# A change to a kernel

A Trainium2 kernel in raw Bass. Each change is traced through the code before it is run; then its result is given, and at the end why.

## The inputs

The reference program's inputs, by name, type and shape:

~~~text
x: float32 [2, 1024, 256]
cond_1024: float32 [2, 256]
L0_cond_w_q: float32 [256, 256]
L0_cond_b_q: float32 [256]
L0_cond_w_k: float32 [256, 256]
L0_cond_b_k: float32 [256]
L0_cond_w_v: float32 [256, 256]
L0_cond_b_v: float32 [256]
L0_cond_w_o: float32 [256, 256]
L0_cond_b_o: float32 [256]
L0_cond_w_f1: float32 [256, 1024]
L0_cond_b_f1: float32 [1024]
L0_cond_w_f2: float32 [1024, 256]
L0_cond_b_f2: float32 [256]
L0_cond_w_ada: float32 [256, 1536]
L0_cond_b_ada: float32 [1536]
~~~

## The kernel

This version passes the check below. Parts that the changes do not touch are left out, as marked.

~~~python
import math
from contextlib import ExitStack
import numpy as np
import concourse.bass as bass
from concourse import mybir
F32 = mybir.dt.float32
F16 = mybir.dt.float16
I32 = mybir.dt.int32
ALU = mybir.AluOpType
ACT = mybir.ActivationFunctionType
AX_X = mybir.AxisListType.X
P = 128
B, S, D, H, FF = 2, 1024, 256, 16, 1024
HD = D // H
KD = D // P
KF = FF // P
TILES = B * S // P
TB = TILES // B
CH = 2
HG = 4
RING = 3
QW = 512
GROUPS = B * (S // QW) * (H // HG)
KT = S // P
KTU = 2
UNITS = GROUPS * KT * KTU
UT = QW // P
LAYER_UNITS = TILES // UT
EPS = 1e-7
EPS2 = EPS * EPS
MAX_TANH = float(np.float32(1.0 - 1e-5))
A = math.atanh(MAX_TANH)
def _beta(a, b):
    return math.exp(math.lgamma(a) + math.lgamma(b) - math.lgamma(a + b))
C = _beta(HD / 2, 0.5) / _beta(D / 2, 0.5)
assert C * C > H and A * A / math.sqrt(HD) < 60
SH1, SC1, G1, SH2, SC2, G2 = range(6)
def _atanh_series():
    w = (0.5 - 0.5 * np.cos(np.pi * (np.arange(2000) + 0.5) / 2000)) / 9
    fit = np.polynomial.chebyshev.Chebyshev.fit(w, np.arctanh(np.sqrt(w)) / np.sqrt(w), 4)
    return [float(c) for c in fit.convert(kind=np.polynomial.Polynomial).coef]
ATANH = _atanh_series()
def group(g):
    n = H // HG
    return g // (2 * n), g // n % 2, g % n
def timeline():
    fill = {}
    def put(unit, *jobs):
        for job in jobs:
            fill.setdefault(int(unit), []).append(job)
    out = [("ada", i) for i in range(6)] + [("u_all", 0)]
    chunks = TB // CH
    out += [("uT", 0), ("za", 0), ("zb", 0)]
    fold = [[("foldT", i) for i in range(4)] + [("foldF", 0)], [("foldF", 1)], [("foldB", 0)], []]
    for c in range(chunks):
        out += fold[c]
        out += [("split", c)]
        if c + 1 < chunks:
            out += [("uT", c + 1), ("za", c + 1), ("zb", c + 1)]
        out += [("qkT", 2 * c), ("qkT", 2 * c + 1)]
    out += [("stage", 0), ("sums_zero", 0)]
    put(2, ("x_stats", 1))
    for c, n in zip(range(chunks, 2 * chunks), PROJ_AT):
        put(n, ("u", c))
        put(n + 3, ("u_sq", c))
        put(n + 4, ("uT", c))
        put(n + 6, ("za", c))
        put(n + 8, ("zb", c))
        put(n + 10, ("split", c))
        put(n + 22, ("qkT", 2 * c))
        put(n + 24, ("qkT", 2 * c + 1))
    def layers(v, n, d):
        put(n, ("oT", 2 * v))
        put(n + d, ("oT", 2 * v + 1))
        put(n + 2 * d, ("y", 2 * v))
        put(n + 3 * d, ("y", 2 * v + 1))
        put(n + 3 * d, ("gy", v))
        put(n + 6 * d, ("mid", v))
        put(n + 8 * d, ("mid_tanh", v))
        put(n + 16 * d, ("u2_norm", v))
        put(n + 18 * d, ("u2T", 2 * v))
        put(n + 19 * d, ("u2T", 2 * v + 1))
        for t in range(UT):
            put(n + (20 + 2 * t) * d, ("ff", UT * v + t))
        put(n + 27 * d, ("end", v))
        put(n + 31 * d, ("end_norm", v))
        put(n + 33 * d, ("end_tanh", v))
    for v, n in enumerate(LAYERS_AT):
        layers(v, n, LAYERS_PACE)
    layers(LAYER_UNITS - 1, UNITS + 8, 1)
    per = KT * KTU
    for n in range(UNITS):
        out.append(("exp", n))
        if n % KTU == KTU - 1 and n >= 2 * KTU - 1:
            out.append(("sums", n // KTU - 1))
        g = n // per
        if n % per == 3 and g:
            out.append(("acc", g - 1))
        if n % per == 8 and g + 1 < GROUPS:
            out.append(("stage", g + 1))
        if n % per == 6 and g:
            out.append(("accT", g - 1))
        out += fill.pop(n, [])
    out += [("sums", UNITS // KTU - 1), ("acc", GROUPS - 1), ("accT", GROUPS - 1)]
    for n in sorted(fill):
        out += fill[n]
    return out
PROJ_AT = (12, 40, 67, 92)
LAYERS_AT = (74, 138, 202)
LAYERS_PACE = 1.6
TIMELINE = timeline()
SCORES, SUMS = 2, 6
def bank_of(kind, n):
    early = n < TB // CH if kind in ("zb",) else n < TB
    return {
        "ada": lambda: SCORES + n, "uT": lambda: 0, "za": lambda: 1, "zv": lambda: 0,
        "zb": lambda: SUMS + 1 if early else 1, "foldT": lambda: SUMS, "foldF": lambda: SUMS,
        "foldB": lambda: SUMS, "qT": lambda: SCORES + 2 * (n % 2) if early else 0,
        "kT": lambda: SCORES + 1 + 2 * (n % 2) if early else 1, "accT": lambda: n % 2,
        "oT": lambda: n % 2, "y": lambda: n % 2, "u2T": lambda: n % 2, "ff": lambda: n % 2,
    }[kind]()
def uses_of_banks():
    at, count = {}, [0] * 8
    for kind, n in TIMELINE:
        keys = {"za": ("za", "zv"), "qkT": ("qT", "kT")}.get(kind, (kind,))
        if kind in ("ada", "uT", "za", "zb", "foldT", "foldF", "foldB", "qkT", "accT", "oT", "y", "u2T", "ff"):
            for key in keys:
                bank = bank_of(key, n)
                at[key, n] = (bank, count[bank])
                count[bank] += 1
    return at, count
BANK_USE, BANK_USES = uses_of_banks()
def build(nc, x, cond_t, w_ada, b_ada, w_qkv, b_qkv, w_o, b_o, w_f1, b_f1, b_f1_cols, w_f2, b_f2, out):
    with ExitStack() as ctx:
        def sb(name, shape, dt=F32):
            return ctx.enter_context(nc.sbuf_tensor(name, shape, dt))
        def sem(name):
            return ctx.enter_context(nc.semaphore(name))
        x_sb = sb("x_sb", [P, TILES, D])
        qT = sb("qT", [P, B, H // 2, S], F16)
        kT = sb("kT", [P, B, H // 2, S], F16)
        kz = sb("kz", [P, 2, HG, S], F16)
# ... lines 143 to 145 left out
        accT = sb("accT", [P, QW])
# ... lines 147 to 150 left out
        bqkv_sb = sb("bqkv_sb", [P, 3 * D])
# ... lines 152 to 160 left out
        uT = proj[:, 512:1024].rearrange("p (t k m) -> p t k m", t=CH, k=KD)
# ... lines 162 to 166 left out
        y_sb, x1 = q_used[:, 0:UT], q_used[:, UT:2 * UT]
        u2 = lay[:, 0]
# ... lines 169 to 181 left out
        def u_of(c):
            return u_batch[:, CH * c:CH * (c + 1)] if CH * c < TB else u_two
        at = [0]
        def cols(n):
            at[0] += n
            return small[:, at[0] - n:at[0]]
        stats = cols(2 * TILES).rearrange("p (t s) -> p t s", s=2)
        x_n2, x_rstd, b1_n2 = cols(TILES), cols(TILES), cols(1)
# ... lines 190 to 193 left out
        rowt = [cols(TB) for _ in range(11)]
        usq, ru, clip_t = cols(TB), cols(TB), cols(TB)
        W3 = CH * 3 * (H + 1)
        ss, rn, split_t = cols(W3), cols(W3), cols(W3)
# ... lines 198 to 200 left out
        s3, n_, al, y2, p_, a_, b_, t_, n2_1, rstd1, r2, usq2, d1, d2, r1 = (cols(UT) for _ in range(15))
        tanh_in, tanh_out = cols(UT), cols(UT)
        st1 = cols(2 * UT).rearrange("p (t s) -> p t s", s=2)
        wk_ps = ctx.enter_context(nc.psum_tensor("wk_ps", [P, 2, 512], F32))
        sc_ps = ctx.enter_context(nc.psum_tensor("sc_ps", [P, 2, 2, QW], F32))
        acc_ps = ctx.enter_context(nc.psum_tensor("acc_ps", [P, 2, QW], F32))
        banks = [wk_ps[:, 0], wk_ps[:, 1], sc_ps[:, 0, 0], sc_ps[:, 0, 1], sc_ps[:, 1, 0], sc_ps[:, 1, 1],
                 acc_ps[:, 0], acc_ps[:, 1]]
# ... lines 209 to 211 left out
        ld_f1, ld_f2, ld_b1, ld_b1c, ld_b2 = sem("ld_f1"), sem("ld_f2"), sem("ld_b1"), sem("ld_b1c"), sem("ld_b2")
        consts = sem("consts")
        bank_full = [sem(f"bank{i}_full") for i in range(8)]
        bank_free = [sem(f"bank{i}_free") for i in range(8)]
        u_ready = sem("u_ready")
        usq_ready = sem("usq_ready")
        z_ready = sem("z_ready")
        zsq_ready = sem("zsq_ready")
        parts_ready = sem("parts_ready")
        kz_ready = sem("kz_ready")
        sums_zeroed = sem("sums_zeroed")
        scores_ready = sem("scores_ready")
        probs_ready = sem("probs_ready")
        sums_done = sem("sums_done")
        acc_ready = sem("acc_ready")
        gy_ready = sem("gy_ready")
        ysq_ready = sem("ysq_ready")
        u2_ready, u2sq_ready = sem("u2_ready"), sem("u2sq_ready")
        norm_ready, tanh_ready = sem("norm_ready"), sem("tanh_ready")
        out_ready, stored = sem("out_ready"), sem("stored")
        b1sq_ready = sem("b1sq_ready")
        dve_chain, pool_chain, act_chain = sem("dve_chain"), sem("pool_chain"), sem("act_chain")
        block = ctx.enter_context(nc.Block())
        @block.sync
        def _(sp):
            sp.dma_start(cond_sb, cond_t).then_inc(ld_cond, 16)
            for i in range(2):
                sp.dma_start(x_sb[:, 4 * i:4 * i + 4], x[:, 4 * i:4 * i + 4]).then_inc(ld_x[i], 16)
            sp.dma_start(ada_sb, w_ada).then_inc(ld_ada, 16)
            sp.dma_start(wqkv_sb[:], w_qkv).then_inc(ld_qkv, 16)
            sp.dma_start(w1_sb, w_f1).then_inc(ld_f1, 16)
            sp.dma_start(w2w1[:, :, 0:D], w_f2).then_inc(ld_f2, 16)
            for i in range(2, 4):
                sp.dma_start(x_sb[:, 4 * i:4 * i + 4], x[:, 4 * i:4 * i + 4]).then_inc(ld_x[i], 16)
            sp.dma_start(wo_sb[:], w_o).then_inc(ld_o, 16)
            for v in range(LAYER_UNITS):
                sp.wait_ge(out_ready, v + 1)
                sp.dma_start(out[:, UT * v:UT * (v + 1)], u2).then_inc(stored, 16)
            sp.wait_ge(stored, 16 * LAYER_UNITS)
        @block.gpsimd
        def _(pool):
            n = 0
            for t in (identf, ident):
                pool.memset(t[:], 0.0).then_inc(pool_chain, 1)
                n += 1
                pool.wait_ge(pool_chain, n)
                pool.affine_select(out=t[:], in_=t[:], compare_op=ALU.not_equal, fill=1.0, base=0,
                                   pattern=[[-1, P]], channel_multiplier=1).then_inc(consts, 1)
            pool.memset(v1[:, :, :, HD:HD + 1], 1.0).then_inc(consts, 1)
            pool.memset(kz[:].bitcast(F32), 0.0).then_inc(consts, 1)
        def full(eng, key, n):
            bank, use = BANK_USE[key, n]
            eng.wait_ge(bank_full[bank], use + 1)
            return banks[bank], bank_free[bank]
        def drained(eng, key, n):
            bank, use = BANK_USE[key, n]
            eng.wait_ge(bank_free[bank], use + 1)
        @block.scalar
        def _(act):
            act.dma_start(bada_sb, b_ada.partition_broadcast(P)).then_inc(ld_bada, 16)
            act.dma_start(bqkv_sb[:], b_qkv.partition_broadcast(P)).then_inc(ld_bqkv, 16)
            act.dma_start(b1c_sb, b_f1_cols).then_inc(ld_b1c, 16)
            act.dma_start(b1_sb, b_f1.partition_broadcast(P)).then_inc(ld_b1, 16)
            act.dma_start(bo_sb[:], b_o.partition_broadcast(P)).then_inc(ld_bo, 16)
            act.dma_start(b2_sb[:], b_f2.partition_broadcast(P)).then_inc(ld_b2, 16)
            def square(a, junk, total):
                return act.activation(junk, a, ACT.Square, accum_out=total)
            def copy(o, key, n):
                bank, freed = full(act, key, n)
                if o.dtype == F16:
                    bank = bank.bitcast(F16)
                if len(o.shape) == 3:
                    bank = bank.rearrange("p (h m) -> p h m", m=o.shape[2])
                act.activation(o, bank, ACT.Copy).then_inc(freed, 1)
            chain = 0
            tanhs = 0
            for kind, n in TIMELINE:
                if kind == "u_all":
                    for t in range(TB):
                        act.wait_ge(u_ready, t + 1)
                        square(u_batch[:, t], lay[:, t // UT, t % UT], usq[:, t:t + 1]).then_inc(usq_ready, 1)
                elif kind == "u_sq":
                    act.wait_ge(u_ready, CH * (n + 1))
                    for t in range(CH):
                        square(u_two[:, t], sq[:, 0, D * t:D * (t + 1)], usq[:, t:t + 1]).then_inc(usq_ready, 1)
# ... lines 297 to 302 left out
                elif kind == "foldB":
                    copy(fg_row[:], kind, n)
                    act.wait_ge(ld_b1, 16)
                    square(b1_sb, b1_sb, b1_n2).then_inc(b1sq_ready, 1)
                elif kind == "split":
                    for t in range(CH):
                        act.wait_ge(z_ready, CH * n + t + 1)
                        act.activation(sq[:, t], z[:, t], ACT.Square).then_inc(zsq_ready, 1)
                elif kind == "qkT" and n < TB:
                    copy(kT[:, 0, :, P * n:P * (n + 1)], "kT", n)
                    copy(qT[:, 0, :, P * n:P * (n + 1)], "qT", n)
                elif kind == "exp":
                    kt = n // KTU
                    act.wait_ge(scores_ready, n + 1)
                    if n % KTU == 0 and kt >= RING:
                        act.wait_ge(sums_done, kt - RING + 1)
                    act.activation(probs[:, kt % RING, 2 * (n % 2):2 * (n % 2) + 2], sc_ps[:, n % 2],
                                   ACT.Exp, scale=1.0 / math.sqrt(HD)).then_inc(probs_ready, 1)
                elif kind == "mid":
                    act.wait_ge(gy_ready, 2 * n + 1)
                    if n:
                        act.wait_ge(stored, 16 * n)
                    for i, (a, total) in enumerate(((y_sb, s1), (x1, s2))):
                        for t in range(UT):
                            last = square(a[:, t], (u2, gz)[i][:, t], total[:, t:t + 1])
                    last.then_inc(ysq_ready, 1)
                elif kind == "u2_norm":
                    act.wait_ge(u2_ready, n + 1)
                    for t in range(UT):
                        last = square(u2[:, t], gz[:, t], usq2[:, t:t + 1])
                    last.then_inc(u2sq_ready, 1)
                elif kind == "end_norm":
                    act.wait_ge(gy_ready, 2 * n + 2)
                    for i, (a, total) in enumerate(((y_sb, s1), (gz, s2))):
                        for t in range(UT):
# ... lines 338 to 349 left out
        def _(pe):
            def take(key, n):
                bank, use = BANK_USE[key, n]
                if use:
                    pe.wait_ge(bank_free[bank], use)
                return banks[bank], bank_full[bank]
            def product(o, lhs, rhs):
                for k in range(KD):
                    mm = pe.matmul(o, lhs(k), rhs(k), start=(k == 0), stop=(k == KD - 1))
                return mm
            def turn(bank, tiles):
                i = 0
                for tile in tiles:
                    for k in range(KD):
                        mm = pe.transpose(bank[:, P * i:P * (i + 1)], tile[:, P * k:P * (k + 1)], identf[:])
                        i += 1
                return mm
            for kind, n in TIMELINE:
# ... lines 368 to 393 left out
                elif kind == "uT":
                    bank, filled = take(kind, n)
                    pe.wait_ge(u_ready, CH * (n + 1))
                    if n == 0:
                        pe.wait_ge(consts, 4)
                    turn(bank, [u_of(n)[:, t] for t in range(CH)]).then_inc(filled, 1)
                elif kind == "za":
                    if n == 0:
                        pe.wait_ge(ld_qkv, 16)
                    drained(pe, "uT", n)
                    bank, filled = take("za", n)
                    product(bank, lambda k: uT[:, 0, k], lambda k: wqkv_sb[:, k, 0:2 * D]).then_inc(filled, 1)
                    bank, filled = take("zv", n)
                    for t in range(CH):
                        mm = product(bank[:, D * t:D * (t + 1)], lambda k: uT[:, t, k],
                                     lambda k: wqkv_sb[:, k, 2 * D:3 * D])
                    mm.then_inc(filled, 1)
                elif kind == "zb":
                    bank, filled = take("zb", n)
                    product(bank, lambda k: uT[:, 1, k], lambda k: wqkv_sb[:, k, 0:2 * D]).then_inc(filled, 1)
                elif kind == "qkT":
                    pe.wait_ge(parts_ready, n // CH + 1)
# ... lines 416 to 422 left out
                elif kind == "exp":
                    g, kt = n // (KT * KTU), n // KTU % KT
                    b, qh, hg = group(g)
                    if n == 0:
                        for i in range(SCORES, SUMS):
                            pe.wait_ge(bank_free[i], BANK_USES[i])
                    if n % (KT * KTU) == 0:
                        pe.wait_ge(kz_ready, g + 1)
                    if n >= 2:
                        pe.wait_ge(probs_ready, n - 1)
                    for j in range(2):
                        mm = pe.matmul(sc_ps[:, n % 2, j], kz[:, g % 2, 2 * (n % 2) + j, P * kt:P * (kt + 1)],
                                       qT[:, b, 2 * hg + n % 2, QW * qh:QW * (qh + 1)], start=True, stop=True)
                    mm.then_inc(scores_ready, 1)
                elif kind == "sums":
                    g, kt = n // KT, n % KT
                    b, _, hg = group(g)
                    pe.wait_ge(probs_ready, KTU * (n + 1))
                    if n == 0:
                        pe.wait_ge(sums_zeroed, 1)
                    if kt == 0 and g >= 2:
                        pe.wait_ge(acc_ready, g - 1)
                    for j in range(HG):
                        mm = pe.matmul(acc_ps[32 * j:32 * j + HD + 1, g % 2], v1[:, TB * b + kt, HG * hg + j],
                                       probs[:, n % RING, j], start=(kt == 0), stop=(kt == KT - 1),
                                       tile_position=(0, 32 * j))
                    mm.then_inc(sums_done, 1)
                elif kind == "accT":
                    bank, filled = take(kind, n)
# ... lines 452 to 479 left out
        def _(dve):
            count = [0]
            def mark(ins):
                count[0] += 1
                ins.then_inc(dve_chain, 1)
                return count[0]
            def after(n):
                dve.wait_ge(dve_chain, n)
            def link(ins):
                after(mark(ins))
            def tt(o, a, b, op):
                return dve.tensor_tensor(o, a, b, op)
            def ts(o, a, s1, op1, s2=None, op2=None):
                if op2 is None:
                    return dve.tensor_scalar(o, a, s1, None, op1)
                return dve.tensor_scalar(o, a, s1, s2, op1, op2)
            def stt(o, a, s, b, op1, op2):
                return dve.scalar_tensor_tensor(o, a, s, b, op1, op2)
            dumps = [0, 0]
            def dot(a, b, o):
                if dumps[-2]:
                    after(dumps[-2])
                ins = dve.tensor_tensor_reduce(dump[:, len(dumps) % 2], a, b, 1.0, 0.0, ALU.mult, ALU.add, o)
                dumps.append(mark(ins))
                return dumps[-1]
            def rsqrt(y, a, t):
                link(ts(y.bitcast(I32), a.bitcast(I32), -0.5, ALU.mult, float(0x5F3759DF), ALU.add))
                for _ in range(3):
                    link(tt(t, y, y, ALU.mult))
                    link(stt(t, t, -0.5, a, ALU.mult, ALU.mult))
                    link(stt(y, t, 1.5, y, ALU.add, ALU.mult))
            def atanh(o, n, w):
                om, q, e2, p1, m1, num, den = (t[:, 0:w] for t in rowt[4:11])
                link(ts(om, n, -1.0, ALU.mult, 1.0, ALU.add))
                link(dve.reciprocal(q, om))
                link(stt(q, n, 1.0, q, ALU.add, ALU.mult))
                link(ts(e2.bitcast(I32), q.bitcast(I32), 0x7F800000, ALU.bitwise_and))
                mark(ts(p1, e2, 1.0, ALU.add))
                mark(ts(m1, e2, -1.0, ALU.mult, 1.0, ALU.add))
                link(ts(q.bitcast(I32), e2.bitcast(I32), 23, ALU.logical_shift_right))
                mark(tt(num, n, p1, ALU.mult))
                mark(tt(den, n, m1, ALU.mult))
                link(ts(q, q.bitcast(I32), 127.0, ALU.subtract, math.log(2.0) / 2, ALU.mult))
                mark(tt(num, num, m1, ALU.add))
                link(tt(den, den, p1, ALU.add))
                link(dve.reciprocal(den, den))
                link(tt(num, num, den, ALU.mult))
                link(tt(den, num, num, ALU.mult))
                link(ts(om, den, ATANH[-1], ALU.mult))
                for c in ATANH[-2:0:-1]:
                    link(stt(om, om, c, den, ALU.add, ALU.mult))
                link(stt(om, om, ATANH[0], num, ALU.add, ALU.mult))
                link(tt(o, om, q, ALU.add))
            def row_norms(st, n2, rstd, w):
                t1, t2, n, s = (t[:, 0:w] for t in rowt[0:4])
                mean, var = st[:, :, 0], st[:, :, 1]
                link(tt(t1, mean, mean, ALU.mult))
                link(tt(t1, t1, var, ALU.add))
                mark(ts(n2, t1, float(D), ALU.mult))
                link(ts(t1, t1, float(D), ALU.mult, EPS2, ALU.max))
                rsqrt(t2, t1, n)
                link(tt(n, t1, t2, ALU.mult))
                link(ts(n, n, MAX_TANH, ALU.min))
                atanh(s, n, w)
                link(tt(s, s, t2, ALU.mult))
                link(tt(t1, s, s, ALU.mult))
                link(tt(t1, t1, var, ALU.mult))
                link(ts(t1, t1, 1e-6, ALU.add))
                rsqrt(t2, t1, n)
                link(tt(rstd, s, t2, ALU.mult))
            def row_stats(st, rows, w):
                last = [mark(dve.bn_stats(bn[:, t], rows[:, t])) for t in range(w)]
                for t in range(w):
                    after(last[t])
                    last[t] = mark(dve.bn_aggr(st[:, t], bn[:, t]))
                after(last[-1])
            def clip(r, n2, t):
                link(ts(n2, n2, EPS2, ALU.max))
                rsqrt(r, n2, t)
                link(ts(r, r, A, ALU.mult, 1.0, ALU.min))
            def modulate(o, rows, st, rstd, scale, shift, w, u_sem, each):
                first = []
                for t in range(w + 1):
                    if t < w:
                        first.append(mark(stt(o(t), rows(t), st(t), scale, ALU.subtract, ALU.mult)))
                    if t:
                        after(first[t - 1])
                        row = stt(o(t - 1), o(t - 1), rstd(t - 1), shift, ALU.mult, ALU.add)
                        if each or t == w:
                            row.then_inc(u_sem, 1)
                        else:
                            mark(row)
            def mobius_norm():
                link(ts(s12, s12, EPS2, ALU.max))
                rsqrt(rs12, s12, ts12)
                mark(ts(r_, r_, A, ALU.mult, 1.0, ALU.min))
                link(tt(n_, s2, r_s2, ALU.mult))
                link(tt(n_, n_, r_, ALU.mult))
                ts(tanh_in, n_, EPS, ALU.max).then_inc(norm_ready, 1)
            def mobius_factors(x2, tanhs):
                dve.wait_ge(norm_ready, tanhs)
                mark(ts(b_, x2, -1.0, ALU.mult, 1.0, ALU.add))
                link(dve.reciprocal(n_, tanh_in))
                link(tt(n_, n_, r_, ALU.mult))
                dve.wait_ge(tanh_ready, tanhs)
                link(tt(al, tanh_out, n_, ALU.mult))
                mark(tt(y2, al, al, ALU.mult))
                mark(stt(p_, s3, 2.0, al, ALU.mult, ALU.mult))
                link(tt(b_, b_, al, ALU.mult))
                mark(tt(y2, y2, s2, ALU.mult))
                link(ts(p_, p_, 1.0, ALU.add))
                mark(tt(a_, p_, y2, ALU.add))
                link(tt(t_, x2, y2, ALU.mult))
                link(tt(t_, t_, p_, ALU.add))
                link(ts(t_, t_, EPS, ALU.max))
                link(dve.reciprocal(t_, t_))
                mark(tt(a_, a_, t_, ALU.mult))
                link(tt(b_, b_, t_, ALU.mult))
            dve.wait_ge(ld_bada, 16)
            for part in (SC1, SC2):
                mark(ts(bada_sb[:, D * part:D * (part + 1)], bada_sb[:, D * part:D * (part + 1)], 1.0, ALU.add))
            for i in range(2):
                dve.wait_ge(ld_x[i], 16)
            row_stats(stats[:, 0:TB], x_sb[:, 0:TB], TB)
            row_norms(stats[:, 0:TB], x_n2[:, 0:TB], x_rstd[:, 0:TB], TB)
            tanhs = 0
            for kind, n in TIMELINE:
                if kind == "ada":
                    bank, freed = full(dve, kind, n)
                    tt(mods[:, n // 3, 2 * (n % 3):2 * (n % 3) + 2].rearrange("p m d -> p (m d)"), bank,
                       bada_sb[:, 512 * (n % 3):512 * (n % 3 + 1)], ALU.add).then_inc(freed, 1)
                elif kind == "x_stats":
                    for i in range(2 * n, 2 * n + 2):
                        dve.wait_ge(ld_x[i], 16)
                    row_stats(stats[:, TB * n:TB * (n + 1)], x_sb[:, TB * n:TB * (n + 1)], TB)
                    row_norms(stats[:, TB * n:TB * (n + 1)], x_n2[:, TB * n:TB * (n + 1)],
                              x_rstd[:, TB * n:TB * (n + 1)], TB)
                elif kind in ("u_all", "u"):
                    w, dst = (TB, u_batch) if kind == "u_all" else (CH, u_two)
                    t0 = 0 if kind == "u_all" else CH * n
                    b = t0 // TB
                    if kind == "u_all":
                        for i in range(6):
# ... lines 623 to 629 left out
                elif kind == "u_sq":
                    dve.wait_ge(usq_ready, CH * (n + 1))
                    clip(ru[:, 0:CH], usq[:, 0:CH], clip_t[:, 0:CH])
                elif kind == "uT" and CH * n >= TB:
                    bank, freed = full(dve, kind, n)
                    dve.tensor_copy(uT.rearrange("p t k m -> p (t k m)"), bank).then_inc(freed, 1)
                elif kind in ("za", "zb"):
                    if n == 0:
                        dve.wait_ge(ld_bqkv, 16)
                    t0 = CH * n if CH * n < TB else 0
                    t = int(kind == "zb")
                    bank, freed = full(dve, kind, n)
                    if n and not t:
                        after(values)
                    stt(z[:, t, 0:2 * D], bank, ru[:, t0 + t:t0 + t + 1], bqkv_sb[:, 0:2 * D],
                        ALU.mult, ALU.add).then_inc(freed, 1)
                    if kind == "za":
                        bank, freed = full(dve, "zv", n)
                        stt(z[:, 0, 2 * D:], bank[:, 0:D], ru[:, t0:t0 + 1], bqkv_sb[:, 2 * D:],
                            ALU.mult, ALU.add).then_inc(z_ready, 1)
                        stt(z[:, 1, 2 * D:], bank[:, D:2 * D], ru[:, t0 + 1:t0 + 2], bqkv_sb[:, 2 * D:],
                            ALU.mult, ALU.add).then_inc(freed, 1)
                    else:
                        drained(dve, "zb", n)
                        dve.sem_inc(z_ready, 1)
                elif kind == "split":
                    nh = CH * 3 * H
                    for t in range(CH):
                        dve.wait_ge(zsq_ready, CH * n + t + 1)
                        link(dve.tensor_reduce(ss[:, 3 * H * t:3 * H * (t + 1)],
                                               sq[:, t].rearrange("p (h e) -> p h e", e=HD), AX_X, ALU.add))
                    link(dve.tensor_reduce(ss[:, nh:], ss[:, 0:nh].rearrange("p (s h) -> p s h", h=H), AX_X, ALU.add))
                    link(ts(ss, ss, EPS2, ALU.max))
                    rsqrt(rn, ss, split_t)
                    link(ts(rn[:, nh:], rn[:, nh:], C * A, ALU.mult, C, ALU.min))
                    link(stt(ss[:, 0:nh].rearrange("p (s h) -> p s h", h=H),
                             rn[:, 0:nh].rearrange("p (s h) -> p s h", h=H), A,
                             rn[:, nh:].unsqueeze(2).to_broadcast([P, CH * 3, H]), ALU.mult, ALU.min))
                    f = ss[:, 0:nh].rearrange("p (t h) -> p t h", t=CH)
                    qk = [mark(tt(z[:, t, 0:2 * D].rearrange("p (h e) -> p h e", e=HD),
                                  z[:, t, 0:2 * D].rearrange("p (h e) -> p h e", e=HD),
                                  f[:, t, 0:2 * H].unsqueeze(2).to_broadcast([P, 2 * H, HD]), ALU.mult))
                          for t in range(CH)]
                    his = []
                    for t in range(CH):
# ... lines 675 to 692 left out
                                f[:, t, 2 * H:3 * H].unsqueeze(2).to_broadcast([P, H, HD]), ALU.mult))
                elif kind == "qkT" and n >= TB:
                    for key, dst in (("kT", kT), ("qT", qT)):
                        bank, freed = full(dve, key, n)
                        dve.tensor_copy(dst[:, 1, :, P * (n - TB):P * (n - TB + 1)],
                                        bank.bitcast(F16).rearrange("p (h m) -> p h m", m=P)).then_inc(freed, 1)
                elif kind == "stage":
                    b, _, hg = group(n)
                    if n == 0:
                        dve.wait_ge(consts, 4)
                    if n >= 2:
                        dve.wait_ge(sums_done, KT * (n - 1))
                    for t in range(TB * b, TB * (b + 1)):
                        drained(dve, "kT", t)
                    for odd in range(2):
                        rows = slice(64 * odd, 64 * odd + 64)
                        last = dve.tensor_copy(kz[rows, n % 2, odd::2], kT[rows, b, 2 * hg:2 * hg + 2])
                    last.then_inc(kz_ready, 1)
                elif kind == "sums_zero":
                    for i in range(SUMS, 8):
                        dve.wait_ge(bank_free[i], BANK_USES[i])
                    dve.memset(acc_ps[:], 0.0).then_inc(sums_zeroed, 1)
                elif kind == "acc":
                    dve.wait_ge(sums_done, KT * (n + 1))
                    if n:
                        full(dve, "accT", n - 1)
                    dve.tensor_copy(accT[:], acc_ps[:, n % 2]).then_inc(acc_ready, 1)
                elif kind == "accT":
                    b, qh, hg = group(n)
# ... lines 722 to 725 left out
                    tt(o.rearrange("p t (h e) -> p t h e", e=HD), rows[:, :, :, 0:HD],
                       rden.unsqueeze(3).to_broadcast([P, UT, HG, HD]), ALU.mult).then_inc(freed, 1)
                elif kind in ("oT", "u2T"):
                    bank, freed = full(dve, kind, n)
                    dve.tensor_copy(tT[:, 2 * (n % 2):2 * (n % 2) + 2].rearrange("p t k m -> p (t k m)"), bank
                                    ).then_inc(freed, 1)
                elif kind == "y":
                    if n == 0:
                        dve.wait_ge(ld_bo, 16)
                    bank, freed = full(dve, kind, n)
                    mark(stt(y_sb[:, 2 * (n % 2)], bank[:, 0:D], 1.0 / C, bo_sb[:], ALU.mult, ALU.add))
                    stt(y_sb[:, 2 * (n % 2) + 1], bank[:, D:], 1.0 / C, bo_sb[:], ALU.mult, ALU.add).then_inc(freed, 1)
                elif kind == "gy":
                    drained(dve, "y", 2 * n + 1)
                    b = UT * n // TB
                    tt(x1, y_sb, mods[:, b, G1].unsqueeze(1).to_broadcast([P, UT, D]), ALU.mult).then_inc(gy_ready, 1)
                    dve.wait_ge(gy_ready, 2 * n + 1)
                    for t in range(UT):
                        last = dot(x1[:, t], x_sb[:, UT * n + t], s3[:, t:t + 1])
                    after(last)
                elif kind == "mid":
                    dve.wait_ge(ysq_ready, 2 * n + 1)
                    mobius_norm()
                elif kind == "mid_tanh":
                    tanhs += 1
                    b = UT * n // TB
                    mobius_factors(x_n2[:, UT * n:UT * (n + 1)], tanhs)
                    xa = [mark(ts(y_sb[:, t], x_sb[:, UT * n + t], a_[:, t:t + 1], ALU.mult)) for t in range(UT)]
                    for t in range(UT):
                        after(xa[t])
                        xa[t] = mark(stt(x1[:, t], x1[:, t], b_[:, t:t + 1], y_sb[:, t], ALU.mult, ALU.add))
                    after(xa[-1])
                    row_stats(st1, x1, UT)
                    row_norms(st1, n2_1, rstd1, UT)
                    if n:
                        dve.wait_ge(stored, 16 * n)
                    modulate(lambda t: u2[:, t], lambda t: x1[:, t], lambda t: st1[:, t, 0:1],
                             lambda t: rstd1[:, t:t + 1], mods[:, b, SC2], mods[:, b, SH2], UT,
                             u2_ready, False)
                    dve.wait_ge(u2_ready, n + 1)
# ... lines 766 to 770 left out
                elif kind == "ff":
                    bank, freed = full(dve, kind, n)
                    t = n % UT
                    mark(dve.tensor_copy(y_sb[:, t], bank[:, 0:D]))
                    after(dumps[-1])
                    dve.tensor_tensor_reduce(dump[:, 0], u2[:, t], bank[:, D:2 * D], 1.0, 0.0, ALU.mult, ALU.add,
                                             d1[:, t:t + 1]).then_inc(freed, 1)
                    drained(dve, kind, n)
                elif kind == "end":
                    b = UT * n // TB
                    mark(tt(d2, d2, r2, ALU.mult))
                    link(tt(t_, r2, r2, ALU.mult))
                    link(tt(d1, d1, t_, ALU.mult))
                    link(stt(d1, d2, 2.0, d1, ALU.mult, ALU.add))
                    if n == 0:
                        dve.wait_ge(b1sq_ready, 1)
                        dve.wait_ge(ld_b2, 16)
                    link(ts(d1, d1, b1_n2, ALU.add))
                    clip(r1, d1, t_)
                    link(tt(r2, r1, r2, ALU.mult))
                    rows = []
                    for t in range(UT):
                        rows.append(mark(stt(gz[:, t], fg_row[:, 0:D], r1[:, t:t + 1], b2_sb[:], ALU.mult, ALU.add)))
                    for t in range(UT):
                        after(rows[t])
                        rows[t] = mark(stt(y_sb[:, t], y_sb[:, t], r2[:, t:t + 1], gz[:, t], ALU.mult, ALU.add))
                    after(rows[-1])
# ... lines 798 to 805 left out
                elif kind == "end_tanh":
# ... lines 807 to 810 left out
                    for t in range(UT):
                        after(xa[t])
                        last = stt(u2[:, t], gz[:, t], b_[:, t:t + 1], y_sb[:, t], ALU.mult, ALU.add)
                        if t < UT - 1:
                            mark(last)
                    last.then_inc(out_ready, 1)
def kernel(x, cond_1024, L0_cond_w_q, L0_cond_b_q, L0_cond_w_k, L0_cond_b_k, L0_cond_w_v, L0_cond_b_v,
           L0_cond_w_o, L0_cond_b_o, L0_cond_w_f1, L0_cond_b_f1, L0_cond_w_f2, L0_cond_b_f2,
# ... lines 819 to 821 left out
    def rows(w):
        w = np.asarray(w)
        return np.ascontiguousarray(w.reshape(-1, P, w.shape[-1]).transpose(1, 0, 2))
# ... lines 825 to 838 left out
    ap = {k: nc.dram_tensor(k, a.shape, mybir.dt.from_np(a.dtype), kind="ExternalInput").ap()
          for k, a in arrays.items()}
    out = nc.dram_tensor("out_x", (P, TILES, D), F32, kind="ExternalOutput").ap()
# ... lines 842 to 847 left out
~~~

## The check

Each version is built for the chip and then run in the instruction-level simulator with its race detector on. The run must end, and the outputs must be finite and agree with the reference within bounds. A version can fail by a data race, a semaphore race, a deadlock, NaN or inf, wrong values, a read of memory that it has not written, or a refusal by the build. The simulator fills memory that was never written with NaN and refuses most reads of bytes that still belong to an earlier tile.

## Change 1, to the kernel above

~~~diff
--- before.py
+++ after.py
@@ -50,41 +50,27 @@
             fill.setdefault(int(unit), []).append(job)
     out = [("ada", i) for i in range(6)] + [("u_all", 0)]
     chunks = TB // CH
-    out += [("uT", 0), ("za", 0), ("zb", 0)]
+    out += [("uT", 0), ("za", 0), ("zv", 0), ("zb", 0)]
     fold = [[("foldT", i) for i in range(4)] + [("foldF", 0)], [("foldF", 1)], [("foldB", 0)], []]
     for c in range(chunks):
+        out += [("split", c), ("parts", c)]
         out += fold[c]
-        out += [("split", c)]
         if c + 1 < chunks:
-            out += [("uT", c + 1), ("za", c + 1), ("zb", c + 1)]
+            out += [("uT", c + 1), ("za", c + 1), ("zv", c + 1), ("zb", c + 1)]
         out += [("qkT", 2 * c), ("qkT", 2 * c + 1)]
     out += [("stage", 0), ("sums_zero", 0)]
-    put(2, ("x_stats", 1))
+    put(1, ("x_stats", 1))
+    put(5, ("x_norm", 1))
     for c, n in zip(range(chunks, 2 * chunks), PROJ_AT):
-        put(n, ("u", c))
-        put(n + 3, ("u_sq", c))
-        put(n + 4, ("uT", c))
-        put(n + 6, ("za", c))
-        put(n + 8, ("zb", c))
-        put(n + 10, ("split", c))
-        put(n + 22, ("qkT", 2 * c))
-        put(n + 24, ("qkT", 2 * c + 1))
+        for kind, later in PROJ_STEPS:
+            put(n + later, (kind, c))
+        put(n + QKT_STEPS[0], ("qkT", 2 * c))
+        put(n + QKT_STEPS[1], ("qkT", 2 * c + 1))
     def layers(v, n, d):
-        put(n, ("oT", 2 * v))
-        put(n + d, ("oT", 2 * v + 1))
-        put(n + 2 * d, ("y", 2 * v))
-        put(n + 3 * d, ("y", 2 * v + 1))
-        put(n + 3 * d, ("gy", v))
-        put(n + 6 * d, ("mid", v))
-        put(n + 8 * d, ("mid_tanh", v))
-        put(n + 16 * d, ("u2_norm", v))
-        put(n + 18 * d, ("u2T", 2 * v))
-        put(n + 19 * d, ("u2T", 2 * v + 1))
-        for t in range(UT):
-            put(n + (20 + 2 * t) * d, ("ff", UT * v + t))
-        put(n + 27 * d, ("end", v))
-        put(n + 31 * d, ("end_norm", v))
-        put(n + 33 * d, ("end_tanh", v))
+        for kind, later in LAYER_STEPS:
+            m = {"oT": 2, "y": 2, "u2T": 2, "ff": UT}.get(kind, 1)
+            for i in range(m):
+                put(n + (later + i * (2 if kind == "ff" else 1)) * d, (kind, m * v + i))
     for v, n in enumerate(LAYERS_AT):
         layers(v, n, LAYERS_PACE)
     layers(LAYER_UNITS - 1, UNITS + 8, 1)
@@ -96,7 +82,7 @@
         g = n // per
         if n % per == 3 and g:
             out.append(("acc", g - 1))
-        if n % per == 8 and g + 1 < GROUPS:
+        if n % per == 2 and g + 1 < GROUPS:
             out.append(("stage", g + 1))
         if n % per == 6 and g:
             out.append(("accT", g - 1))
@@ -105,9 +91,14 @@
     for n in sorted(fill):
         out += fill[n]
     return out
-PROJ_AT = (12, 40, 67, 92)
+PROJ_AT = (12, 38, 62, 86)
+PROJ_STEPS = (("u", 0), ("u_sq", 2), ("uT", 4), ("za", 6), ("zv", 8), ("zb", 9), ("split", 11), ("parts", 14))
+QKT_STEPS = (20, 22)
+LAYER_STEPS = (("oT", 0), ("y", 2), ("gy", 4), ("mid", 7), ("mid_tanh", 9), ("x1", 10), ("x1_norm", 14),
+               ("x1_rstd", 18), ("u2", 21), ("u2_norm", 24), ("u2T", 24), ("ff", 26), ("end", 33), ("end_y", 36),
+               ("end_norm", 39), ("end_tanh", 42))
 LAYERS_AT = (74, 138, 202)
-LAYERS_PACE = 1.6
+LAYERS_PACE = 1.2
 TIMELINE = timeline()
 SCORES, SUMS = 2, 6
 def bank_of(kind, n):
@@ -122,8 +113,8 @@
 def uses_of_banks():
     at, count = {}, [0] * 8
     for kind, n in TIMELINE:
-        keys = {"za": ("za", "zv"), "qkT": ("qT", "kT")}.get(kind, (kind,))
-        if kind in ("ada", "uT", "za", "zb", "foldT", "foldF", "foldB", "qkT", "accT", "oT", "y", "u2T", "ff"):
+        keys = {"qkT": ("kT", "qT")}.get(kind, (kind,))
+        if kind in ("ada", "uT", "za", "zv", "zb", "foldT", "foldF", "foldB", "qkT", "accT", "oT", "y", "u2T", "ff"):
             for key in keys:
                 bank = bank_of(key, n)
                 at[key, n] = (bank, count[bank])
@@ -215,7 +206,6 @@
         bank_free = [sem(f"bank{i}_free") for i in range(8)]
         u_ready = sem("u_ready")
         usq_ready = sem("usq_ready")
-        z_ready = sem("z_ready")
         zsq_ready = sem("zsq_ready")
         parts_ready = sem("parts_ready")
         kz_ready = sem("kz_ready")
@@ -232,6 +222,13 @@
         b1sq_ready = sem("b1sq_ready")
         dve_chain, pool_chain, act_chain = sem("dve_chain"), sem("pool_chain"), sem("act_chain")
         block = ctx.enter_context(nc.Block())
+        def full(eng, key, n):
+            bank, use = BANK_USE[key, n]
+            eng.wait_ge(bank_full[bank], use + 1)
+            return banks[bank], bank_free[bank]
+        def drained(eng, key, n):
+            bank, use = BANK_USE[key, n]
+            eng.wait_ge(bank_free[bank], use + 1)
         @block.sync
         def _(sp):
             sp.dma_start(cond_sb, cond_t).then_inc(ld_cond, 16)
@@ -244,9 +241,21 @@
             for i in range(2, 4):
                 sp.dma_start(x_sb[:, 4 * i:4 * i + 4], x[:, 4 * i:4 * i + 4]).then_inc(ld_x[i], 16)
             sp.dma_start(wo_sb[:], w_o).then_inc(ld_o, 16)
-            for v in range(LAYER_UNITS):
-                sp.wait_ge(out_ready, v + 1)
-                sp.dma_start(out[:, UT * v:UT * (v + 1)], u2).then_inc(stored, 16)
+            for kind, n in TIMELINE:
+                if kind == "stage":
+                    b, _, hg = group(n)
+                    if n == 0:
+                        sp.wait_ge(consts, 4)
+                    if n >= 2:
+                        sp.wait_ge(scores_ready, KTU * KT * (n - 1))
+                    for t in range(TB * b, TB * (b + 1)):
+                        drained(sp, "kT", t)
+                    for odd in range(2):
+                        rows = slice(64 * odd, 64 * odd + 64)
+                        sp.dma_start(kz[rows, n % 2, odd::2], kT[rows, b, 2 * hg:2 * hg + 2]).then_inc(kz_ready, 16)
+                elif kind == "end_tanh":
+                    sp.wait_ge(out_ready, n + 1)
+                    sp.dma_start(out[:, UT * n:UT * (n + 1)], u2).then_inc(stored, 16)
             sp.wait_ge(stored, 16 * LAYER_UNITS)
         @block.gpsimd
         def _(pool):
@@ -259,13 +268,6 @@
                                    pattern=[[-1, P]], channel_multiplier=1).then_inc(consts, 1)
             pool.memset(v1[:, :, :, HD:HD + 1], 1.0).then_inc(consts, 1)
             pool.memset(kz[:].bitcast(F32), 0.0).then_inc(consts, 1)
-        def full(eng, key, n):
-            bank, use = BANK_USE[key, n]
-            eng.wait_ge(bank_full[bank], use + 1)
-            return banks[bank], bank_free[bank]
-        def drained(eng, key, n):
-            bank, use = BANK_USE[key, n]
-            eng.wait_ge(bank_free[bank], use + 1)
         @block.scalar
         def _(act):
             act.dma_start(bada_sb, b_ada.partition_broadcast(P)).then_inc(ld_bada, 16)
@@ -306,7 +308,7 @@
                     square(b1_sb, b1_sb, b1_n2).then_inc(b1sq_ready, 1)
                 elif kind == "split":
                     for t in range(CH):
-                        act.wait_ge(z_ready, CH * n + t + 1)
+                        drained(act, ("zv", "zb")[t], n)
                         act.activation(sq[:, t], z[:, t], ACT.Square).then_inc(zsq_ready, 1)
                 elif kind == "qkT" and n < TB:
                     copy(kT[:, 0, :, P * n:P * (n + 1)], "kT", n)
@@ -403,6 +405,7 @@
                     drained(pe, "uT", n)
                     bank, filled = take("za", n)
                     product(bank, lambda k: uT[:, 0, k], lambda k: wqkv_sb[:, k, 0:2 * D]).then_inc(filled, 1)
+                elif kind == "zv":
                     bank, filled = take("zv", n)
                     for t in range(CH):
                         mm = product(bank[:, D * t:D * (t + 1)], lambda k: uT[:, t, k],
@@ -427,7 +430,7 @@
                         for i in range(SCORES, SUMS):
                             pe.wait_ge(bank_free[i], BANK_USES[i])
                     if n % (KT * KTU) == 0:
-                        pe.wait_ge(kz_ready, g + 1)
+                        pe.wait_ge(kz_ready, 32 * (g + 1))
                     if n >= 2:
                         pe.wait_ge(probs_ready, n - 1)
                     for j in range(2):
@@ -530,7 +533,7 @@
                     link(stt(om, om, c, den, ALU.add, ALU.mult))
                 link(stt(om, om, ATANH[0], num, ALU.add, ALU.mult))
                 link(tt(o, om, q, ALU.add))
-            def row_norms(st, n2, rstd, w):
+            def row_norm(st, n2, w):
                 t1, t2, n, s = (t[:, 0:w] for t in rowt[0:4])
                 mean, var = st[:, :, 0], st[:, :, 1]
                 link(tt(t1, mean, mean, ALU.mult))
@@ -541,9 +544,11 @@
                 link(tt(n, t1, t2, ALU.mult))
                 link(ts(n, n, MAX_TANH, ALU.min))
                 atanh(s, n, w)
+            def row_rstd(st, rstd, w):
+                t1, t2, n, s = (t[:, 0:w] for t in rowt[0:4])
                 link(tt(s, s, t2, ALU.mult))
                 link(tt(t1, s, s, ALU.mult))
-                link(tt(t1, t1, var, ALU.mult))
+                link(tt(t1, t1, st[:, :, 1], ALU.mult))
                 link(ts(t1, t1, 1e-6, ALU.add))
                 rsqrt(t2, t1, n)
                 link(tt(rstd, s, t2, ALU.mult))
@@ -601,7 +606,8 @@
             for i in range(2):
                 dve.wait_ge(ld_x[i], 16)
             row_stats(stats[:, 0:TB], x_sb[:, 0:TB], TB)
-            row_norms(stats[:, 0:TB], x_n2[:, 0:TB], x_rstd[:, 0:TB], TB)
+            row_norm(stats[:, 0:TB], x_n2[:, 0:TB], TB)
+            row_rstd(stats[:, 0:TB], x_rstd[:, 0:TB], TB)
             tanhs = 0
             for kind, n in TIMELINE:
                 if kind == "ada":
@@ -612,8 +618,9 @@
                     for i in range(2 * n, 2 * n + 2):
                         dve.wait_ge(ld_x[i], 16)
                     row_stats(stats[:, TB * n:TB * (n + 1)], x_sb[:, TB * n:TB * (n + 1)], TB)
-                    row_norms(stats[:, TB * n:TB * (n + 1)], x_n2[:, TB * n:TB * (n + 1)],
-                              x_rstd[:, TB * n:TB * (n + 1)], TB)
+                elif kind == "x_norm":
+                    row_norm(stats[:, TB * n:TB * (n + 1)], x_n2[:, TB * n:TB * (n + 1)], TB)
+                    row_rstd(stats[:, TB * n:TB * (n + 1)], x_rstd[:, TB * n:TB * (n + 1)], TB)
                 elif kind in ("u_all", "u"):
                     w, dst = (TB, u_batch) if kind == "u_all" else (CH, u_two)
                     t0 = 0 if kind == "u_all" else CH * n
@@ -633,26 +640,27 @@
                 elif kind == "uT" and CH * n >= TB:
                     bank, freed = full(dve, kind, n)
                     dve.tensor_copy(uT.rearrange("p t k m -> p (t k m)"), bank).then_inc(freed, 1)
-                elif kind in ("za", "zb"):
+                elif kind in ("za", "zv", "zb"):
                     if n == 0:
                         dve.wait_ge(ld_bqkv, 16)
                     t0 = CH * n if CH * n < TB else 0
-                    t = int(kind == "zb")
                     bank, freed = full(dve, kind, n)
-                    if n and not t:
-                        after(values)
-                    stt(z[:, t, 0:2 * D], bank, ru[:, t0 + t:t0 + t + 1], bqkv_sb[:, 0:2 * D],
-                        ALU.mult, ALU.add).then_inc(freed, 1)
                     if kind == "za":
-                        bank, freed = full(dve, "zv", n)
-                        stt(z[:, 0, 2 * D:], bank[:, 0:D], ru[:, t0:t0 + 1], bqkv_sb[:, 2 * D:],
-                            ALU.mult, ALU.add).then_inc(z_ready, 1)
+                        if n:
+                            after(values)
+                        stt(z[:, 0, 0:2 * D], bank, ru[:, t0:t0 + 1], bqkv_sb[:, 0:2 * D],
+                            ALU.mult, ALU.add).then_inc(freed, 1)
+                    elif kind == "zv":
+                        mark(stt(z[:, 0, 2 * D:], bank[:, 0:D], ru[:, t0:t0 + 1], bqkv_sb[:, 2 * D:],
+                                 ALU.mult, ALU.add))
                         stt(z[:, 1, 2 * D:], bank[:, D:2 * D], ru[:, t0 + 1:t0 + 2], bqkv_sb[:, 2 * D:],
                             ALU.mult, ALU.add).then_inc(freed, 1)
                     else:
-                        drained(dve, "zb", n)
-                        dve.sem_inc(z_ready, 1)
+                        stt(z[:, 1, 0:2 * D], bank, ru[:, t0 + 1:t0 + 2], bqkv_sb[:, 0:2 * D],
+                            ALU.mult, ALU.add).then_inc(freed, 1)
                 elif kind == "split":
+                    if n:
+                        after(values)
                     nh = CH * 3 * H
                     for t in range(CH):
                         dve.wait_ge(zsq_ready, CH * n + t + 1)
@@ -665,7 +673,8 @@
                     link(stt(ss[:, 0:nh].rearrange("p (s h) -> p s h", h=H),
                              rn[:, 0:nh].rearrange("p (s h) -> p s h", h=H), A,
                              rn[:, nh:].unsqueeze(2).to_broadcast([P, CH * 3, H]), ALU.mult, ALU.min))
-                    f = ss[:, 0:nh].rearrange("p (t h) -> p t h", t=CH)
+                elif kind == "parts":
+                    f = ss[:, 0:CH * 3 * H].rearrange("p (t h) -> p t h", t=CH)
                     qk = [mark(tt(z[:, t, 0:2 * D].rearrange("p (h e) -> p h e", e=HD),
                                   z[:, t, 0:2 * D].rearrange("p (h e) -> p h e", e=HD),
                                   f[:, t, 0:2 * H].unsqueeze(2).to_broadcast([P, 2 * H, HD]), ALU.mult))
@@ -696,18 +705,6 @@
                         bank, freed = full(dve, key, n)
                         dve.tensor_copy(dst[:, 1, :, P * (n - TB):P * (n - TB + 1)],
                                         bank.bitcast(F16).rearrange("p (h m) -> p h m", m=P)).then_inc(freed, 1)
-                elif kind == "stage":
-                    b, _, hg = group(n)
-                    if n == 0:
-                        dve.wait_ge(consts, 4)
-                    if n >= 2:
-                        dve.wait_ge(sums_done, KT * (n - 1))
-                    for t in range(TB * b, TB * (b + 1)):
-                        drained(dve, "kT", t)
-                    for odd in range(2):
-                        rows = slice(64 * odd, 64 * odd + 64)
-                        last = dve.tensor_copy(kz[rows, n % 2, odd::2], kT[rows, b, 2 * hg:2 * hg + 2])
-                    last.then_inc(kz_ready, 1)
                 elif kind == "sums_zero":
                     for i in range(SUMS, 8):
                         dve.wait_ge(bank_free[i], BANK_USES[i])
@@ -748,15 +745,20 @@
                     mobius_norm()
                 elif kind == "mid_tanh":
                     tanhs += 1
-                    b = UT * n // TB
                     mobius_factors(x_n2[:, UT * n:UT * (n + 1)], tanhs)
+                elif kind == "x1":
                     xa = [mark(ts(y_sb[:, t], x_sb[:, UT * n + t], a_[:, t:t + 1], ALU.mult)) for t in range(UT)]
                     for t in range(UT):
                         after(xa[t])
                         xa[t] = mark(stt(x1[:, t], x1[:, t], b_[:, t:t + 1], y_sb[:, t], ALU.mult, ALU.add))
                     after(xa[-1])
                     row_stats(st1, x1, UT)
-                    row_norms(st1, n2_1, rstd1, UT)
+                elif kind == "x1_norm":
+                    row_norm(st1, n2_1, UT)
+                elif kind == "x1_rstd":
+                    row_rstd(st1, rstd1, UT)
+                elif kind == "u2":
+                    b = UT * n // TB
                     if n:
                         dve.wait_ge(stored, 16 * n)
                     modulate(lambda t: u2[:, t], lambda t: x1[:, t], lambda t: st1[:, t, 0:1],
@@ -777,7 +779,6 @@
                                              d1[:, t:t + 1]).then_inc(freed, 1)
                     drained(dve, kind, n)
                 elif kind == "end":
-                    b = UT * n // TB
                     mark(tt(d2, d2, r2, ALU.mult))
                     link(tt(t_, r2, r2, ALU.mult))
                     link(tt(d1, d1, t_, ALU.mult))
@@ -788,6 +789,8 @@
                     link(ts(d1, d1, b1_n2, ALU.add))
                     clip(r1, d1, t_)
                     link(tt(r2, r1, r2, ALU.mult))
+                elif kind == "end_y":
+                    b = UT * n // TB
                     rows = []
                     for t in range(UT):
                         rows.append(mark(stt(gz[:, t], fg_row[:, 0:D], r1[:, t:t + 1], b2_sb[:], ALU.mult, ALU.add)))
~~~

### Trace

1. Hunks in order.
 - `timeline()`: `zv` split from `za`; `parts` split from `split`; fold items moved after `split`/`parts`; `x_norm` split from `x_stats`; projection and layer offsets become tables. `stage` g+1 moves from `n % per == 8` to `== 2`.
 - Constants: `PROJ_AT`, `LAYERS_AT` pace 1.2, step tables.
 - `uses_of_banks`: `zv` counted alone; `qkT` keys ordered kT, qT.
 - `z_ready` removed; `full`/`drained` moved above the sync block.
 - SP: walks TIMELINE; `stage` becomes two DMAs kT→kz, each adding 16 to `kz_ready`; stores sit at `end_tanh`.
 - ACT `split`: waits on `zv`/`zb` bank frees.
 - PE: separate `zv` branch; waits `kz_ready` at `32 * (g + 1)`.
 - DVE: `row_norms` split in two; `za/zv/zb` rewritten; `parts`, `x1`, `x1_norm`, `x1_rstd`, `u2`, `end_y` split off; `stage` removed.

2. Sizes. TILES=16, TB=8, CH=2, KT=8, KTU=2, per=16, GROUPS=16, UNITS=256, UT=4, LAYER_UNITS=4. Groups 0–7 have b=0, groups 8–15 b=1.

3. `zv` split and banks. Is the bank bookkeeping still consistent? `za` uses bank 1 and `zv` bank 0; PE, DVE and ACT walk the same TIMELINE, and `at[key, n]` now counts `zv` at its own place. PE's `take("zv")` waits for the earlier users of bank 0. The order kT, qT touches two different banks, early (3/2 or 5/4) and late (1/0), so counts hold.

4. `z_ready` removal. ACT reads `z[:, 0]` after the `zv` bank is freed, by DVE's second `zv` stt, which follows the `za` stt and the first `zv` stt on DVE. For t=1 it waits for `zb`'s free, behind the second `zv` stt. The old first increment, `.then_inc(z_ready, 1)` on the `zv` stt, likewise relied on the `za` stt ahead of it. The Trainium skill calls the VectorE queue strict FIFO, which supports that order.

5. `split`/`parts`. Can `ss` be overwritten between them? `parts` reads `f = ss[:, 0:CH * 3 * H]`. Late items lie 3 units apart (first chunk: 23 and 26), and only another `split` writes `ss`, the next one at 38+11=49, guarded by `after(values)`. At the first chunk `if n:` skips that wait, where `values` does not yet exist. Moving the folds behind `parts` changes queue order alike for all engines; the fold bodies are left out (partly left out: kernel).

6. Row-norm halves. `row_rstd` reads `t2` and `s` left in `rowt` by `row_norm`. Layer steps 14 and 18 at pace 1.2 are units n+16 and n+21. Other writers of `rowt` in the timeline are `x_norm` at unit 5 and other layers, 64 units apart; a layer spans 42×1.2=50 units. Layer 2 ends at 202+50=252, layer 3 begins at 264. `link` ends both atanh and rsqrt, so the values have landed.

7. Layer order. y at 2,3; gy 4; u2 at 21; u2_norm and u2T from 24; ff 26,28,30,32; end 33; end_y 36. int() of the scaled values keeps this order. `b` is now set in `u2` and in `end_y`, ahead of their uses. `r1`, `r2` pass from `end` to `end_y` behind `link`. `u2` still carries `dve.wait_ge(stored, 16 * n)`.

8. SP deadlock? SP now blocks at `end_tanh` before later stages. `end_tanh` 0 stands at unit 124; stage 8 stands at unit 114, before it, and stage 9 at 130, after it, needed at unit 144. Stage g+1 at unit 16g+2 waits `scores_ready` 16g, reached by units already past. Every wait points backwards in TIMELINE, so no cycle appears.

9. Waits lost with the DVE `stage`. DVE's `kz_ready` used to follow its qT copies for b=1 too; the SP version waits only for `drained(sp, "kT", t)`. Does PE at unit 128 read qT unordered? The last `qkT` is at 86+22=108, with qT in bank 0. PE takes bank 0 for `accT` 6 at unit 118 (16·7+6), and `take` waits for that bank's earlier frees, qT included. For b=0 PE waits `bank_free[i], BANK_USES[i]` on all score banks. Both are closed.

10. The kz slot. Stage n≥2 overwrites slot n%2, last read by group n−2; `sp.wait_ge(scores_ready, KTU * KT * (n - 1))` gives 16 for n=2, so group 0's matmuls have completed. Shapes: `kz[rows, n % 2, odd::2]` is [64,2,1024], matching kT's slice, both F16, so HWDGE with no cast. `consts` at 4 covers the Pool memset of kz.

11. `kz_ready` counting. Which increments can satisfy the wait for 32? SP at stage 0 issues two DMAs (+16 each). The next SP item is stage 1, at unit 2. For n=1 `if n >= 2` skips the `scores_ready` wait, and `drained(sp, "kT", t)` for t=0..7 names the same counts already passed in stage 0. Nothing holds SP: stage 1's two DMAs are issued directly behind stage 0's. Four DMAs worth 64 are in flight on one semaphore.
 PE at unit 0 runs `pe.wait_ge(kz_ready, 32 * (g + 1))`, that is 32. The value 32 can be reached by partial counts from all four, while stage 0's second DMA has not landed. The Trainium skill says that completion is not FIFO per issuing engine, and that two DMAs in flight sharing one semaphore let a wait pass before the earlier has landed; it wants one semaphore per in-flight slot. Nothing between the stages waits on `kz_ready`.

12. Later groups. Stage 2 waits for scores 16, which proves only that PE passed its wait for 32; stage 1's DMAs need not be complete, so the wait for 64 can likewise be met by stage 2's increments. The middle trip (stage 9 after scores 128) has the same shape. By contrast `stored` is serialised: the next store waits for `out_ready`, behind waits on `stored` itself. The load DMAs shown each have a semaphore of their own.

13. Weighing. Steps 3–10 close. Steps 11 and 12 do not: PE's very first `kz_ready` wait can be met by the wrong DMA's increments, with stage 0's kz rows unordered against the matmul as the consequence. In simulated timing the values may well come out right, since stage 0 is issued first, so wrong numbers are less likely than the detector's complaint. The detector would most naturally name it as a semaphore race on `kz_ready`; a data race on kz is the second reading. A pass is left only if the detector treats one queue's DMAs as completing in order. The forecast is a failure by a semaphore race.

Verdict before the run: it fails with a semaphore race (chance of passing: 27 in 100).

### Result

The version failed with a semaphore race.

~~~text
SemaphoreRace: PE (I-1445) waits for semaphore $137 kz_ready >= 32, which can be met by SP (I-71) (incremented it to 16), SP (I-72) (incremented it to 32) and also by SP (I-81) (incremented it to 48), SP (I-82) (incremented it to 64): on hardware the wait may pass after either.
~~~

## Trying a fix

Step 11 found this. I-71 and I-72 are stage 0's two DMAs (16, 32), I-81 and I-82 stage 1's (48, 64), and I-1445 is PE's first wait. One semaphore per kz slot closes it and step 12's later groups too; only stages 0 and 1 lack a wait between them.

~~~diff
--- before.py
+++ after.py
@@ -209,5 +209,5 @@
         zsq_ready = sem("zsq_ready")
         parts_ready = sem("parts_ready")
-        kz_ready = sem("kz_ready")
+        kz_ready = [sem(f"kz{i}_ready") for i in range(2)]
         sums_zeroed = sem("sums_zeroed")
         scores_ready = sem("scores_ready")
@@ -253,5 +253,6 @@
                     for odd in range(2):
                         rows = slice(64 * odd, 64 * odd + 64)
-                        sp.dma_start(kz[rows, n % 2, odd::2], kT[rows, b, 2 * hg:2 * hg + 2]).then_inc(kz_ready, 16)
+                        sp.dma_start(kz[rows, n % 2, odd::2], kT[rows, b, 2 * hg:2 * hg + 2]
+                                     ).then_inc(kz_ready[n % 2], 16)
                 elif kind == "end_tanh":
                     sp.wait_ge(out_ready, n + 1)
@@ -431,5 +432,5 @@
                             pe.wait_ge(bank_free[i], BANK_USES[i])
                     if n % (KT * KTU) == 0:
-                        pe.wait_ge(kz_ready, 32 * (g + 1))
+                        pe.wait_ge(kz_ready[g % 2], 32 * (g // 2 + 1))
                     if n >= 2:
                         pe.wait_ge(probs_ready, n - 1)
~~~

Each slot gets 32 per stage, so group g needs 32 * (g // 2 + 1). Stage n adds to its slot only after scores_ready reaches 16 * (n - 1), which follows PE's wait for group n - 2. The next increments are therefore ordered after the wait. One more semaphore is taken, but the change removed z_ready. The main risk is a second fault in the split steps or in left-out lines, hidden by this first message. Chance of passing: 82 in 100.

The patched version passed the check.

The run confirms that separate slot counts clear the message with nothing behind it; the patched version was not run on a chip. The patch cures the fault and gives up no overlap. "only stages 0 and 1 lack a wait between them" is false as worded: stage 1 has its `drained` waits, already met, and later `scores_ready` waits leave the previous stage's DMAs unordered. "PE's first wait" is its first on `kz_ready`.

## Why change 1 failed

The Trainium skill's DMA page gives the rule: completion is not FIFO per issuing engine, and each in-flight slot needs its own semaphore. The two DMAs of one stage may share one, as the wait wants both in full. In the old kernel DVE made both copies and the last added 1, so one in-order engine gave the count. A chip could read stale kz rows; for this kernel that is not run.

The trace in hindsight. The forecast was right, and step 11 decided it. One false number, in step 6: layers "64 units apart" holds for 74, 138 and 202, but the last starts at 256 + 8 = 264, which is 62 after 202; the gap to 252 still closes the point. The result settles step 13's doubt whether one queue's DMAs count as completing in order: they do not. Step 12's later stages share the fault; the patched version removes it there too. Step 5 rests partly on left-out lines, and so does step 6 on who else writes `rowt`. Step 13's guess that values may come out right stays not run.

To carry over. When a staging copy moves from a compute engine to DMAs, check each later transfer that adds to the same semaphore and that the consumer's wait does not count. It is safe when it is ordered after that wait, or after the increments that the wait counts. If it is ordered after neither, the shared count does not tell the transfers apart: give each in-flight slot its own semaphore, or add the missing order.
